# A change to a kernel

A Trainium2 kernel in raw Bass. Each change is traced through the code before it is run; then its result is given, and at the end why.

## The inputs

From the reference program:

~~~python
kernel_name = 'mk_metaformer_d4_conv_nchw256_r4_f77283'
~~~

The reference program's inputs, by name, type and shape:

~~~text
x: float32 [16, 64, 16, 16]
L0_conv_proj_w: float32 [64, 64]
L0_conv_proj_b: float32 [64]
L0_conv_emb: float32 [1024, 64]
L0_ffn_gate_w: float32 [64, 8]
L0_ffn_gate_b: float32 [8]
L0_ffn_W1: float32 [8, 64, 128]
L0_ffn_b1: float32 [8, 128]
L0_ffn_W2: float32 [8, 128, 64]
L0_ffn_b2: float32 [8, 64]
L1_conv_qkv_w0: float32 [192, 64]
L1_conv_qkv_b0: float32 [192]
L1_conv_qkv_w1: float32 [192, 64]
L1_conv_qkv_b1: float32 [192]
L1_conv_qkv_w2: float32 [192, 64]
L1_conv_qkv_b2: float32 [192]
L1_conv_proj_w: float32 [64, 64]
L1_conv_proj_b: float32 [64]
L1_ffn_router_w: float32 [8, 64]
L1_ffn_w1: float32 [8, 64, 64]
L1_ffn_b1: float32 [8, 64]
L1_ffn_w2: float32 [8, 64, 64]
L1_ffn_b2: float32 [8, 64]
L2_conv_W: float32 [64, 64]
L2_conv_bias: float32 [64]
L2_ffn_gate_w: float32 [64, 16]
L2_ffn_gate_b: float32 [16]
L2_ffn_w1: float32 [16, 64, 128]
L2_ffn_w2: float32 [16, 64, 128]
L2_ffn_w3: float32 [16, 128, 64]
L3_conv_conv_w: float32 [64, 64]
L3_conv_conv_b: float32 [64]
L3_conv_bn_gamma: float32 [64]
L3_conv_bn_beta: float32 [64]
L3_ffn_gate_w: float32 [64, 8]
L3_ffn_gate_b: float32 [8]
L3_ffn_W1: float32 [8, 64, 128]
L3_ffn_b1: float32 [8, 128]
L3_ffn_W2: float32 [8, 128, 64]
L3_ffn_b2: float32 [8, 64]
~~~

## The kernel

This version passes the check below. Parts that the changes do not touch are left out, as marked.

~~~python
from collections import namedtuple
from contextlib import ExitStack, contextmanager
import numpy as np
import concourse.bass as bass
from concourse import mybir
F32 = mybir.dt.float32
BF16 = mybir.dt.bfloat16
U32 = mybir.dt.uint32
ALU = mybir.AluOpType
ACT = mybir.ActivationFunctionType
AX = mybir.AxisListType.X
P = 128
# ... lines 13 to 15 left out
PLACES = SIDE * SIDE
# ... lines 17 to 34 left out
def weight_columns():
    at, where = 0, []
    for f in FFN:
        w = dict(up=at)
        at += f["E"] * f["H"]
        if f["gated"]:
            w["up2"] = at
            at += f["E"] * f["H"]
        w["gate"] = at
        at += f["E"]
        where.append(w)
    return where, at
# ... lines 47 to 53 left out
class Order:
    def __init__(self, eng, sem):
        self.eng, self.sem, self.base, self.n = eng, sem, 0, 0
    def step(self, ins):
        ins.then_inc(self.sem, 1)
        self.n += 1
        return self.base + self.n
    def then(self, ins):
        self.eng.wait_ge(self.sem, self.step(ins))
    def then_apart(self, ins, m):
        wait_apart(self.eng, m, self.sem, self.step(ins))
    @contextmanager
    def turns(self, count, per):
        start = self.base + self.n
        with self.eng.Fori(0, count) as i:
            self.base, self.n = i * per + start, 0
            yield i
            assert self.n == per, f"{self.n} steps a turn, not {per}"
        self.base, self.n = start + count * per, 0
# ... lines 73 to 80 left out
def ln_stats(dve, o, m, x, n, done):
    for j in range(n):
        ins = dve.bn_stats(m.stats[:, j, :], x[:, j, :])
    o.then_apart(ins, m)
    for j in range(n):
        ins = dve.bn_aggr(m.mv[:, j, :], m.stats[:, j, :])
    ins.then_inc(done, 1)
def ln_rstd(pool, o, m, n, eps, done):
    o.then(pool.tensor_scalar(m.veps[:, 0:n], m.mv[:, 0:n, 1], eps, 1.0, ALU.add, ALU.mult))
    pool.tensor_tensor(m.rstd[:, 0:n], m.veps[:, 0:n], m.minus_half[:, 0:n], ALU.pow).then_inc(done, 1)
def ln_apply(dve, o, m, x, n, done):
    o.then(dve.tensor_tensor(m.xc[:, 0:n, :], x, bcast(m.mv[:, 0:n, 0:1], [P, n, C]), ALU.subtract))
    dve.tensor_tensor(m.xn[:, 0:n, :], m.xc[:, 0:n, :], bcast(m.rstd[:, 0:n].unsqueeze(2), [P, n, C]),
# ... lines 94 to 110 left out
def load_rest(q, nc, m, s, d, next_pair):
# ... lines 112 to 116 left out
    for half in range(2):
        rows = slice(half * C, half * C + C)
        for f, (cfg, w) in enumerate(zip(FFN, WHERE)):
            E, H = cfg["E"], cfg["H"]
            ups = {0: [d.L0_ffn_W1], 1: [d.L1_ffn_w1], 2: [d.L2_ffn_w1, d.L2_ffn_w2], 3: [d.L3_ffn_W1]}[f]
            for key, up in zip(("up", "up2"), ups):
# ... lines 123 to 142 left out
    for slot, off in ((1, 0), (2, C), (3, 2 * C)):
        for (a, b), at, w, bias in (((0, 32), 0, d.L1_conv_qkv_w0, d.L1_conv_qkv_b0),
                                    ((56, 64), 32, d.L1_conv_qkv_w2, d.L1_conv_qkv_b2),
                                    ((32, 56), 40, d.L1_conv_qkv_w1, d.L1_conv_qkv_b1)):
            to = slice(at, at + b - a)
# ... lines 148 to 221 left out
def c0_scores(pe, m, s, g, j, b):
# ... lines 223 to 225 left out
    at = slice(b * 512 + j * P, b * 512 + (j + 1) * P)
    za, zb = m.xa[:, at], m.xb[:, at]
# ... lines 228 to 240 left out
    def turn(g, b, ahead=True):
# ... lines 242 to 303 left out
def c0_dve(dve, nc, m, s):
# ... lines 305 to 316 left out
    dve.memset(m.xfp[C:C + 1, :], 1.0)
    dve.memset(m.ot1[C:C + 1, :], 1.0)
    o.then(dve.memset(m.maxparts[:, :, :, :], 0.0))
    dve.memset(m.maxrest[:, :, :], 0.0).then_inc(s.padded, 1)
    dve.sem_inc(s.c0_read, 2)
    c0_dve_arrive(dve, o, m, s, 0, True)
    c0_dve_norm(dve, o, m, s, 0, True)
    c0_dve_first(dve, nc, m, s, o)
    def rest(g, b):
        dve.wait_ge(s.c0_z1, 2 * g + 1)
        dve.tensor_tensor(m.z_rest, m.ps[:, 4, :], m.xa[:, b * 512:b * 512 + 512], ALU.subtract).then_inc(s.c0_rest, 1)
    def third(g, b):
        dve.wait_ge(s.c0_z2, g + 1)
        z3 = m.xb[C:P, b * 512:b * 512 + 512]
        dve.tensor_tensor(z3, m.z_rest[C:P, :], z3, ALU.subtract).then_inc(s.c0_z, 1)
    rest(0, 0)
    third(0, 0)
    def argmax(g, j, first=False):
        wait_apart(dve, m, s.c0_scored, g * PT + j + 1)
        sc = m.ps[:, 2 * (j % 2):2 * (j % 2) + 2, :].rearrange("p a k -> p (a k)")
        n = o.step(dve.max(m.best[:, j, :], sc))
        dve.wait_ge(s.dve_order, n)
        if not first:
            wait_apart(dve, m, s.c0_gathered[j], g * 16)
        dve.max_index(m.code[:, j, :], m.best[:, j, :], sc).then_inc(s.c0_read, 1)
    def turn(g, b, first=False):
        c0_dve_arrive(dve, o, m, s, g + 1, False)
        argmax(g, 0, first)
        c0_dve_norm(dve, o, m, s, g + 1, False)
        argmax(g, 1, first)
        rest(g + 1, 1 - b)
        argmax(g, 2, first)
        third(g + 1, 1 - b)
        argmax(g, 3, first)
    turn(0, 0, True)
    with o.turns(PAIRS // 2 - 1, 2 * C0_STEPS) as i:
        turn(2 * i + 1, 1)
        turn(2 * i + 2, 0)
    for j in range(PT):
        argmax(PAIRS - 1, j)
C0_STEPS = 7
def c0_pool(pool, nc, m, s, d):
    o = m.pool_order
    pool.wait_ge(s.ones_rows, 1)
    wait_apart(pool, m, s.c0_mv, 1)
    ln_rstd(pool, o, m, PT, 1e-6, s.c0_rstd)
    def gather(g, j):
        wait_apart(pool, m, s.c0_read, 2 + g * PT + j + 1)
        pool.indirect_dma_start(m.zq[j][:, :], None, d.L0_conv_emb,
                                bass.IndirectOffsetOnAxis(ap=m.code[:, j, 0:1], axis=0))\
            .then_inc(s.c0_gathered[j], 16)
    def add(g):
        for j in range(PT):
            wait_apart(pool, m, s.c0_gathered[j], g * 16 + 16)
            x = m.X[:, bass.ds(g * PT + j, 1), :].rearrange("p a c -> p (a c)")
            ins = pool.tensor_tensor(x, x, m.zq[j][:, :], ALU.add)
        o.then(ins)
    def turn(g, first=False):
        cols = bass.ds(g * WCHUNK, WCHUNK)
        wait_apart(pool, m, s.c0_mv, g + 2)
        ln_rstd(pool, o, m, PT, 1e-6, s.c0_rstd)
        if not first:
            add(g - 1)
        gather(g, 0)
        pool.wait_ge(s.split_a, g + 1)
        pool.tensor_tensor(m.wrest[:, :], m.wall[:, cols], m.w1[:, cols], ALU.subtract).then_inc(s.split_r, 1)
        gather(g, 1)
        gather(g, 2)
        pool.wait_ge(s.split_b, g + 1)
        o.then(pool.tensor_tensor(m.w3[0:C, cols], m.wrest[0:C, :], m.w2[0:C, cols], ALU.subtract))
        gather(g, 3)
    turn(0, True)
    with o.turns(PAIRS - 2, 3) as g:
        turn(g + 1)
    add(PAIRS - 2)
    for j in range(PT):
        gather(PAIRS - 1, j)
    add(PAIRS - 1)
def ffn_counts(l):
    f = FFN[l]
# ... lines 397 to 406 stand in the diff
        pe.wait_ge(q.logits_read, sb + 1)
        t6 = m.ps[:, 6, :].bitcast(BF16)
        t7 = m.ps[:, 7, :].bitcast(BF16)
        for t in range(ST):
            pe.transpose(t6[:, t * P:(t + 1) * P], m.parts[:, t, 0:2, :], m.identb[:])
            ins = pe.transpose(t7[:, t * P:(t + 1) * P], m.parts[:, t, 1:3, :], m.identb[:])
        ins.then_inc(q.transposed, 1)
    def three(out, lhs, rhs, stop=True):
        for k, (a, b) in enumerate(zip(lhs, rhs)):
            ins = pe.matmul(out, a, b, start=(k == 0), stop=(k == 2 and stop))
        return ins
    def logits(sb):
        pe.wait_ge(q.xa, sb + 1)
        pe.wait_ge(q.xb, sb + 1)
        gate = slice(w["gate"], w["gate"] + E)
        for t in range(ST):
            a, b = m.xa[:, t * P:(t + 1) * P], m.xb[:, t * P:(t + 1) * P]
            ins = three(m.ps[:, 6, t * E:(t + 1) * E], (a, a, b), (m.w1[:, gate], m.w2[:, gate], m.w3[:, gate]))
        ins.then_inc(q.logits, 1)
    def hidden(sb, u):
        pe.wait_ge(q.act, sb * U + u + 1)
        g, half = u // 2, u % 2
        a, b = (x[:, half * HALF:(half + 1) * HALF] for x in (m.xa, m.xb))
        outs = ((w["up"], u % 4),) if not f["gated"] else ((w["up"], 2 * (u % 2)), (w["up2"], 2 * (u % 2) + 1))
        for at, bank in outs:
            cols = slice(at + g * P, at + (g + 1) * P)
            ins = three(m.ps[:, bank, :], (m.w1[:, cols], m.w2[:, cols], m.w3[:, cols]), (a, a, b))
        ins.then_inc(q.hidden, 1)
    def down(sb, e):
        g, i = e // per, e % per
        pe.wait_ge(q.act, free + sb * U + 2 * g + 2)
        pe.wait_ge(q.weighed, sb * E + e + 1)
        bank = 4 + e % 2
        if f["b2"]:
            pe.matmul(m.ps[:, bank, :], m.ones3[:, :], bcast(m.b2p[:, E2[l] + e, :].unsqueeze(1), [3, ST, C]),
                      start=True, stop=True)
        rows = slice(i * f["H"], (i + 1) * f["H"])
        for t in range(ST):
            ins = pe.matmul(m.ps[:, bank, t * C:(t + 1) * C], m.hid[rows, g % 2, t * P:(t + 1) * P],
                            m.down[l][rows, g, :], start=not f["b2"], stop=True, skip_group_check=f["b2"])
        ins.then_inc(q.down, 1)
    def turn(sb, ahead):
        for u in range(U):
            hidden(sb, u)
            g = u // 2
# ... lines 452 to 461 stand in the diff
            logits(sb + 1)
    transposes(0)
    logits(0)
    with pe.Fori(0, SUPERS - 1) as sb:
        turn(sb, True)
    turn(SUPERS - 1, False)
# ... lines 468 to 474 stand in the diff
            if not first:
                act.wait_ge(q.transposed, sb)
            act.activation(m.parts[:, :, 1, :], m.xn[:, :, :], ACT.Copy).then_inc(q.part1, 1)
        else:
            act.wait_ge(q.rest, sb + 1)
            act.activation(m.parts[:, :, 0, :], m.xc[:, :, :], ACT.Copy).then_inc(q.part2, 1)
    def evacuate(sb, first):
        act.wait_ge(q.transposed, sb + 1)
        if not first:
            act.wait_ge(q.hidden, sb * U)
        act.activation(m.xb[:, :], m.ps[:, 7, :].bitcast(BF16), ACT.Copy).then_inc(q.xb, 1)
    def exps(sb):
        act.wait_ge(q.below_max, sb + 1)
        act.activation(m.ex[:, 0:ST, 0:E + 1], m.below[:, 0:ST, 0:E + 1], ACT.Exp).then_inc(q.exps, 1)
    def unit(sb, u):
        g, half = u // 2, u % 2
        act.wait_ge(q.hidden, sb * U + u + 1)
        if half == 0:
            act.wait_ge(q.down, sb * E + (g + 1) * per)
        out = m.hid[:, g % 2, half * HALF:(half + 1) * HALF]
        if f["gated"]:
            act.wait_ge(q.act, sb * U + u + 1)
            act.activation(m.silu[:, half, :], m.ps[:, 2 * half, :], ACT.Silu).then_inc(q.silu, 1)
        else:
            bias = m.b1t[:, E1[l] + g:E1[l] + g + 1]
            act.activation(out, m.ps[:, u % 4, :], ACT.Gelu, bias=bias).then_inc(q.act, 1)
    def turn(sb, ahead):
        for g in range(G):
            unit(sb, 2 * g)
# ... lines 504 to 513 stand in the diff
    part(0, 1, True)
    evacuate(0, True)
    with act.Fori(0, SUPERS - 1) as sb:
        turn(sb, True)
    turn(SUPERS - 1, False)
def ffn_dve(dve, nc, m, s, l):
    f, q = FFN[l], s.ffn[l]
    E, G, per, U = ffn_counts(l)
    o = Order(dve, q.order)
    dve.sem_inc(q.weighed, 2)
    dve.sem_inc(q.logits_read, 1)
    def stats(sb):
        ln_stats(dve, o, m, m.X[:, bass.ds(sb * ST, ST), :], ST, q.mv)
    def norm(sb):
        dve.wait_ge(q.rstd, sb + 1)
        x = m.X[:, bass.ds(sb * ST, ST), :]
        ln_apply(dve, o, m, x, ST, q.xn)
        if f["keep"]:
            dve.wait_ge(q.xn, sb + 1)
            o.then(dve.tensor_tensor(x, x, m.xn[:, :, :], ALU.add))
    def rest(sb):
        dve.wait_ge(q.part1, sb + 1)
        dve.tensor_tensor(m.xc[:, :, :], m.xn[:, :, :], m.parts[:, :, 1, :], ALU.subtract).then_inc(q.rest, 1)
    def third(sb):
        dve.wait_ge(q.part2, sb + 1)
        dve.tensor_tensor(m.parts[:, :, 2, :], m.xc[:, :, :], m.parts[:, :, 0, :], ALU.subtract)\
            .then_inc(q.parts, 1)
    def evacuate(sb, first):
        dve.wait_ge(q.transposed, sb + 1)
        if not first:
            dve.wait_ge(q.hidden, sb * U)
        dve.tensor_copy(m.xa[:, :], m.ps[:, 6, :].bitcast(BF16)).then_inc(q.xa, 1)
    def router(sb):
        dve.wait_ge(q.logits, sb + 1)
        lg = m.lg[:, :, 0:E]
        raw = m.ps[:, 6, 0:ST * E].rearrange("p (t e) -> p t e", e=E)
        if f["gate_b"]:
            ins = dve.tensor_tensor(lg, raw, bcast(m.gate_b[l][:, :].unsqueeze(1), [P, ST, E]), ALU.add)
        else:
            ins = dve.tensor_copy(lg, raw)
        ins.then_inc(q.logits_read, 1)
        wait_apart(dve, m, q.logits_read, sb + 2)
        for t in range(ST):
            ins = dve.max(m.top[:, t, :], m.lg[:, t, 0:E])
        o.then(ins)
        dve.tensor_tensor(m.below[:, :, 0:E], lg, bcast(m.top[:, :, 0:1], [P, ST, E]), ALU.subtract)
        dve.tensor_tensor(m.below[:, :, E], m.top[:, :, 1], m.top[:, :, 0], ALU.subtract).then_inc(q.below_max, 1)
        for t in range(ST):
# ... lines 562 to 567 stand in the diff
                                    bcast(m.topf[:, :, k:k + 1], shape), ALU.is_equal)
        o.step(ins)
        dve.wait_ge(q.exps, sb + 1)
        o.then(dve.tensor_reduce(m.sums[:, :], m.ex[:, :, 0:E], AX, ALU.add))
        o.then(dve.reciprocal(m.prob[:, 0, :], m.sums[:, :]))
        o.then(dve.tensor_tensor(m.prob[:, 1, :], m.ex[:, :, E], m.prob[:, 0, :], ALU.mult))
        if f["renorm"]:
            o.then(dve.tensor_tensor(m.sums[:, :], m.prob[:, 0, :], m.prob[:, 1, :], ALU.add))
            if f["floor"] is not None:
                o.then(dve.tensor_scalar(m.sums[:, :], m.sums[:, :], f["floor"], None, ALU.max))
            o.then(dve.reciprocal(m.rsum[:, :], m.sums[:, :]))
            o.then(dve.tensor_tensor(m.prob[:, :, :], m.prob[:, :, :], bcast(m.rsum[:, :].unsqueeze(1), [P, 2, ST]),
                                     ALU.mult))
        for k in range(2):
            ins = dve.tensor_tensor(m.hit[:, k, :, 0:E], m.hit[:, k, :, 0:E],
                                    bcast(m.prob[:, k, :].unsqueeze(2), shape), ALU.mult)
        o.then(ins)
        o.then(dve.tensor_tensor(m.cw[:, :, 0:E], m.hit[:, 0, :, 0:E], m.hit[:, 1, :, 0:E], ALU.add))
    def gate(sb, u):
        g, half = u // 2, u % 2
        dve.wait_ge(q.silu, sb * U + u + 1)
        if half == 0:
            dve.wait_ge(q.down, sb * E + (g + 1) * per)
        dve.tensor_tensor(m.hid[:, g % 2, half * HALF:(half + 1) * HALF], m.silu[:, half, :],
                          m.ps[:, 2 * half + 1, :], ALU.mult).then_inc(q.act, 1)
    def weigh(sb, e):
        dve.wait_ge(q.down, 2 * per + sb * E + e + 1)
        dve.wait_ge(q.added, sb * E + e + 1)
        dve.tensor_tensor(m.prod[:, e % 2, :, :], m.ps[:, 4 + e % 2, :].rearrange("p (t c) -> p t c", c=C),
                          bcast(m.cw[:, :, e:e + 1], [P, ST, C]), ALU.mult).then_inc(q.weighed, 1)
# ... lines 598 to 620 stand in the diff
            evacuate(sb + 1, False)
    stats(0)
    norm(0)
    rest(0)
    third(0)
    evacuate(0, True)
    with o.turns(SUPERS - 1, FFN_STEPS[l]) as sb:
        turn(sb, True)
    turn(SUPERS - 1, False)
FFN_STEPS = [11, 16, 14, 11]
def ffn_pool(pool, nc, m, s, l):
    f, q = FFN[l], s.ffn[l]
    E, G, per, U = ffn_counts(l)
    o = Order(pool, q.pool_order)
    free = 2 if f["gated"] else 4
    pool.sem_inc(q.added, 2)
    pool.sem_inc(q.act, free)
    pool.sem_inc(q.down, 2 * per)
    def add(sb, e):
        x = m.X[:, bass.ds(sb * ST, ST), :]
        pool.wait_ge(q.weighed, 2 + sb * E + e + 1)
        wait_apart(pool, m, q.added, 2 + sb * E + e)
        pool.tensor_tensor(x, x, m.prod[:, e % 2, :, :], ALU.add).then_inc(q.added, 1)
    def rstd(sb):
        wait_apart(pool, m, q.mv, sb + 1)
# ... lines 646 to 653 stand in the diff
BANKS3 = 4 * 160 + 256 + 3 * 128
Q_PARTS = (0, 0, 0, 1, 1, 2)
K_PARTS = (0, 1, 2, 0, 1, 0)
SPLIT_ROWS = 6 * HD
BLOCKS = 5
LOW = 3
def row_parity(ap):
    return ap.rearrange("p (im a py x) -> p im py a x", im=2, py=2, x=SIDE)
def by_parity(ap):
    return ap.rearrange("p (im py a x) -> p im py a x", im=2, py=2, x=SIDE)
HEAD = [(0, 0, 0, 0, "near"), (0, 1, 0, 160, "near"), (0, 2, 0, 320, "near"), (1, 0, 1, 0, "near"),
        (1, 1, 1, 160, "all"), (1, 2, 2, 0, "rows"), (1, 3, 2, 128, "rows"), (1, 4, 2, 256, "rows")]
BANK_COLS = (480, 416, 384)
BANK_AT = (0, 480, 896)
def make_sel(pool, m, s):
    o = m.pool_order
    o.then(pool.memset(m.sel, 0.0))
    for side, parts in enumerate((Q_PARTS, K_PARTS)):
        for k, part in enumerate(parts):
            for half, first, n in ((0, 0, LOW), (1, LOW, HEADS - LOW)):
                src = m.ident[:, side * C + first * HD:side * C + (first + n) * HD]
                ins = pool.tensor_copy(m.sel[:, side, part, 0:n, half * C + k * HD:half * C + (k + 1) * HD],
                                       src.rearrange("p (n d) -> p n d", d=HD))
    o.step(ins)
def c1_pe(pe, nc, m, s):
    pe.sem_inc(s.c1_o, 2)
    def tokens(p):
        pe.wait_ge(s.c1_xn, p + 1)
        wait_apart(pe, m, s.c1_max, 4 * p + 1)
        for t in range(PT):
            ins = pe.transpose(m.ps[0:C, 0, t * P:(t + 1) * P], m.xn[:, t, :], m.ident[:])
        ins.then_inc(s.c1_nt, 1)
    def queries_keys(p):
        pe.wait_ge(s.c1_xf, p + 1)
        pe.matmul(m.ps[:, 1, :], m.wqk[:, :], m.xf[:, :], start=True, stop=True).then_inc(s.c1_qk, 1)
    def values_of_tokens(p):
        for t in range(PT):
            cols = slice(t * P, (t + 1) * P)
            for x, a, b in ((m.xf, 0, 40), (m.xfp, 40, 64)):
                ins = pe.matmul(m.ps[:, 0, t * C + a:t * C + b], x[:, cols], m.wv[:, a:b], start=True, stop=True)
        ins.then_inc(s.c1_v, 1)
    def spread(p):
        pe.wait_ge(s.c1_part3, p + 1)
        for b in range(BLOCKS):
            for side, (read, done) in enumerate(((s.c1_qs, s.c1_selq), (s.c1_ks, s.c1_selk))):
                pe.wait_ge(read, BLOCKS * p + b + 1)
                out = m.ps[:, 1 + side, :]
                if b < 2:
                    for k in range(3):
                        ins = pe.matmul(out, m.sel[:, side, k, b, :], m.qkp[:, k, :], start=(k == 0), stop=(k == 2))
                    ins.then_inc(done, 1)
                    continue
                if b == 2:
                    for k in range(3):
                        pe.matmul(out[0:C, :], m.sel[:, side, k, b, 0:C], m.qkp[:, k, :],
                                  start=(k == 0), stop=(k == 2))
                for im in range(2):
                    for k in range(3):
                        ins = pe.matmul(out[C:P, im * PLACES:(im + 1) * PLACES], m.sel[:, side, k, b, C:P],
                                        row_parity(m.qkp[:, k, :])[:, im], start=(k == 0), stop=(k == 2))
                ins.then_inc(done, 1)
    def logits(first_bank, stationary, moving, rows, i):
        for b, (n, at) in enumerate(zip(BANK_COLS, (None, MASK_AT["near"], MASK_AT["rows"]))):
            mask = m.mask[:, i * MASK_TILE:(i + 1) * MASK_TILE]
            if b == 1:
                rhs = mask[:, 0:416]
            else:
                kind, w = (("near", 160), None, ("rows", 128))[b]
                rhs = bcast(mask[:, MASK_AT[kind]:MASK_AT[kind] + w].unsqueeze(1), [P, 3, w])
            pe.matmul(m.ps[:, first_bank + b, 0:n], m.identb[:, :], rhs, start=True, stop=True)
        for half, block, b, col, kind in HEAD:
            r = slice(C * half, C * half + rows)
            w = WIDTH[kind]
            lo = dict(near=i * (PLACES - 160), rows=i * P, all=0)[kind]
            ins = pe.matmul(m.ps[:, first_bank + b, col:col + w],
                            stationary(r, block, slice(i * P, (i + 1) * P)), moving(r, block, slice(lo, lo + w)),
                            start=False, stop=True, skip_group_check=True)
        return ins
    def of_image(x, im):
        return lambda r, b, c: x[r, b, im * PLACES + c.start:im * PLACES + c.stop]
# ... lines 734 to 757 left out
    def weigh(p, im):
# ... lines 759 to 763 left out
        for i in range(2):
            for h, (_, _, b, col, kind) in enumerate(HEAD):
# ... lines 766 to 776 left out
                elif kind == "rows":
# ... lines 778 to 831 left out
def c1_act(act, nc, m, s):
    for sem in (s.c1_p, s.c1_ot_read, s.c1_ks):
        act.sem_inc(sem, 1)
    def exps(p, n):
# ... lines 836 to 838 left out
        for b, (k, at) in enumerate(zip(BANK_COLS, BANK_AT)):
            ins = act.activation(m.pt[:, n, at:at + k], m.ps[:, 3 + b, 0:k], ACT.Exp)
# ... lines 841 to 849 left out
        for py in range(2):
# ... lines 851 to 870 left out
        for py in range(2):
# ... lines 872 to 901 left out
def c1_dve(dve, nc, m, s):
# ... lines 903 to 905 left out
    def stats(p):
        ln_stats(dve, o, m, m.X[:, bass.ds(p * PT, PT), :], PT, s.c1_mv)
    def norm(p, first=False):
        dve.wait_ge(s.c1_rstd, p + 1)
        if not first:
            dve.wait_ge(s.c1_nt, p)
        ln_apply(dve, o, m, m.X[:, bass.ds(p * PT, PT), :], PT, s.c1_xn)
    def rest(p):
        dve.wait_ge(s.c1_part1, p + 1)
        dve.tensor_tensor(m.qk_rest, m.ps[:, 1, :], m.qkp[:, 0, :], ALU.subtract).then_inc(s.c1_rest, 1)
        dve.wait_ge(s.c1_part2, p + 1)
        dve.tensor_tensor(m.qkp[:, 2, :], m.qk_rest, m.qkp[:, 1, :], ALU.subtract).then_inc(s.c1_part3, 1)
# ... lines 918 to 930 left out
    def with_padding(p, im):
# ... lines 932 to 939 left out
        for half, first, n in ((0, 0, LOW), (1, LOW, HEADS - LOW)):
            at = half * C + SPLIT_ROWS
            ins = dve.tensor_copy(m.maxes[:, t, 0:n, at:at + 3], m.maxparts[:, :, first:first + n, :])
        ins.then_inc(s.c1_m, 1)
    def q2(p, im):
# ... lines 945 to 947 left out
        for i in range(2):
            at = im * PLACES + i * P
            mt = m.ps[:, 6 + i, :].bitcast(BF16)[:, 0:BLOCKS * P].rearrange("p (b q) -> p b q", b=BLOCKS)
            ins = dve.tensor_tensor(m.q2[:, :, i * P:(i + 1) * P], m.qs[:, :, at:at + P], mt, ALU.add)
# ... lines 952 to 968 left out
    def turn(p, behind, ahead):
        maxima(p, 0)
        if ahead:
            stats(p + 1)
# ... lines 973 to 976 left out
        if ahead:
            norm(p + 1)
# ... lines 979 to 985 left out
        if ahead:
            rest(p + 1)
# ... lines 988 to 990 left out
    stats(0)
    norm(0, True)
    rest(0)
# ... lines 994 to 1003 left out
def c1_pool(pool, nc, m, s):
# ... lines 1005 to 1007 left out
    def rstd(p):
        wait_apart(pool, m, s.c1_mv, p + 1)
        ln_rstd(pool, o, m, PT, 1e-6, s.c1_rstd)
# ... lines 1011 to 1015 left out
    rstd(0)
    vals(0)
    with o.turns(PAIRS - 1, 1) as p:
        rstd(p + 1)
        vals(p + 1)
def c2_pe(pe, nc, m, s):
# ... lines 1022 to 1033 left out
    def turn(p, ahead):
        pe.wait_ge(s.c2_xf, p + 2)
        pe.wait_ge(s.c2_relu, 2 * p + 1)
        for im in range(2):
            for i in range(2):
                at = im * PLACES
                ins = pe.matmul(m.ps[:, 3 + im, i * PLACES:(i + 1) * PLACES],
                                m.xf[0:C, at + i * P:at + (i + 1) * P], m.xf[0:C, at:at + PLACES],
# ... lines 1042 to 1089 left out
def c2_dve(dve, nc, m, s):
# ... lines 1091 to 1093 left out
    def stats(p):
        ln_stats(dve, o, m, m.X[:, bass.ds(p * PT, PT), :], PT, s.c2_mv)
    def norm(p, first=False):
        dve.wait_ge(s.c2_rstd, p + 1)
        if not first:
            dve.wait_ge(s.c2_nt, p)
        ln_apply(dve, o, m, m.X[:, bass.ds(p * PT, PT), :], PT, s.c2_xn)
        dve.wait_ge(s.c2_xn, p + 1)
        o.then(dve.tensor_tensor(m.xc[:, 0:PT, :], m.xn[:, 0:PT, :], m.xn[:, 0:PT, :], ALU.mult))
        o.then(dve.tensor_reduce(m.n2[:, 0:PT], m.xc[:, 0:PT, :], AX, ALU.add))
        o.then(dve.tensor_scalar(m.n2[:, 0:PT], m.n2[:, 0:PT], 1e-30, None, ALU.max))
        if not first:
            dve.wait_ge(s.c2_inv, 2 * p + 1)
            dve.wait_ge(s.c2_nq, p)
        o.then(dve.reciprocal(m.rn2[:, :], m.n2[:, 0:PT]))
        dve.tensor_tensor(m.diag, bcast(m.ident[:, :].unsqueeze(1), [P, PT, P]),
                          bcast(m.rn2[:, :].unsqueeze(2), [P, PT, P]), ALU.mult).then_inc(s.c2_diag, 1)
# ... lines 1111 to 1118 left out
    def turn(p, ahead):
        if ahead:
            stats(p + 1)
        inverses(p)
        if ahead:
            norm(p + 1)
# ... lines 1125 to 1133 left out
    stats(0)
    norm(0, True)
# ... lines 1136 to 1241 left out
def c3_dve(dve, nc, m, s):
# ... lines 1243 to 1245 left out
    def stats(p):
        ln_stats(dve, o, m, m.X[:, bass.ds(p * PT, PT), :], PT, s.c3_mv)
# ... lines 1248 to 1252 left out
    def first(p, behind, ahead):
# ... lines 1254 to 1256 left out
        dve.tensor_tensor(xn, m.xc[:, 0:PT, :], bcast(m.rstd[:, 0:PT].unsqueeze(2), [P, PT, C]), ALU.mult)\
            .then_inc(s.c3_xn, 1)
        if ahead:
            stats(p + 1)
# ... lines 1261 to 1267 left out
    stats(0)
# ... lines 1269 to 1366 left out
FFN_SEMS = ["mv", "rstd", "xn", "part1", "rest", "part2", "parts", "transposed", "xa", "xb", "logits",
# ... lines 1368 to 1381 left out
def program(nc, d, out):
    with ExitStack() as ctx:
        m = Memory()
        def sb(name, shape, dt=F32):
# ... lines 1386 to 1403 left out
        m.stats = sb("stats", [P, ST, 6])
        m.mv = sb("mv", [P, ST, 2])
        m.veps = sb("veps", [P, ST])
        m.rstd = sb("rstd", [P, ST])
# ... lines 1408 to 1436 left out
        m.parts = sb("parts", [P, ST, 3, C], BF16)
# ... lines 1438 to 1444 left out
        m.qkp = m.parts[:, :, :, :].rearrange("p t k c -> p (t k c)").rearrange("p (k n) -> p k n", k=3)
        m.qk_rest = m.xa[:, :].bitcast(F32)
        m.z_rest = m.parts[:, :, :, :].rearrange("p t k c -> p (t k c)")[:, 0:1024].bitcast(F32)
# ... lines 1448 to 1604 left out
def attention_tables():
    mask = np.zeros((P, MASK_COLS), np.float32)
    padn = np.zeros((P, 2, HEADS), np.float32)
    for t in range(2):
        for r in range(P):
            for (ks, dil, heads), (kind, lo) in zip(RANGES, (("near", 0), ("rows", 1), ("all", 2))):
# ... lines 1611 to 1637 left out
def constants():
# ... lines 1639 to 1641 left out
    for half in range(2):
        at = half * C + SPLIT_ROWS
        minus_rows[at:at + 3] = -1.0
# ... lines 1645 to 1668 left out
~~~

## The check

Each version is built for the chip and then run in the instruction-level simulator with its race detector on. The run must end, and the outputs must be finite and agree with the reference within bounds. A version can fail by a data race, a semaphore race, a deadlock, NaN or inf, wrong values, a read of memory that it has not written, or a refusal by the build. The simulator fills memory that was never written with NaN and refuses most reads of bytes that still belong to an earlier tile.

## Change 1, to the kernel above

~~~diff
--- before.py
+++ after.py
@@ -397,10 +397,10 @@
     per = P // f["H"]
     G = f["E"] // per
     return f["E"], G, per, 2 * G
+AHEAD = {4: ((0, 1, 2, 2), (2, 3), 3), 8: ((1, 2, 3, 4), (3, 4), 5), 16: ((3, 4, 6, 8), (5, 7), 10)}
 def ffn_pe(pe, nc, m, s, l):
     f, w, q = FFN[l], WHERE[l], s.ffn[l]
     E, G, per, U = ffn_counts(l)
-    ahead_at = min(4, G - 1)
     free = 2 if f["gated"] else 4
     def transposes(sb):
         pe.wait_ge(q.parts, sb + 1)
@@ -452,10 +452,8 @@
             if u % 2 and g > 0:
                 for i in range(per):
                     down(sb, (g - 1) * per + i)
-            if u % 2 and g == ahead_at - 1 and ahead and G > 4:
+            if u % 2 and g == AHEAD[G][2] and ahead:
                 transposes(sb + 1)
-        if ahead and G <= 4:
-            transposes(sb + 1)
         for i in range(per):
             down(sb, (G - 1) * per + i)
         if ahead:
@@ -468,7 +466,6 @@
 def ffn_act(act, nc, m, s, l):
     f, q = FFN[l], s.ffn[l]
     E, G, per, U = ffn_counts(l)
-    flat = m.parts
     def part(sb, k, first):
         if k == 0:
             act.wait_ge(q.xn, sb + 1)
@@ -504,10 +501,9 @@
             unit(sb, 2 * g + 1)
             if g == 0:
                 exps(sb)
-            if ahead and g == min(2, G - 3):
-                part(sb + 1, 0, False)
-            if ahead and g == min(3, G - 2):
-                part(sb + 1, 1, False)
+            for k in range(2):
+                if ahead and g == AHEAD[G][1][k]:
+                    part(sb + 1, k, False)
         if ahead:
             evacuate(sb + 1, False)
     part(0, 0, True)
@@ -562,6 +558,7 @@
             ins = dve.max_index(m.topi[:, t, :], m.top[:, t, :], m.lg[:, t, 0:E])
         o.then(ins)
         o.then(dve.tensor_copy(m.topf[:, :, :], m.topi[:, :, 0:2]))
+    def combine(sb):
         shape = [P, ST, E]
         for k in range(2):
             ins = dve.tensor_tensor(m.hit[:, k, :, 0:E], bcast(m.iota[:, 0:E].unsqueeze(1), shape),
@@ -598,23 +595,22 @@
     def turn(sb, ahead):
         if not f["gated"]:
             router(sb)
-        pieces = [lambda: stats(sb + 1), lambda: norm(sb + 1), lambda: rest(sb + 1), lambda: third(sb + 1)]
+            combine(sb)
+        steps = (stats, norm, rest, third)
         for g in range(G):
             if f["gated"]:
                 gate(sb, 2 * g)
                 gate(sb, 2 * g + 1)
                 if g == 0:
                     router(sb)
+                if g == 1:
+                    combine(sb)
             if g > 0:
                 for i in range(per):
                     weigh(sb, (g - 1) * per + i)
-            if ahead:
-                if G > 4:
-                    if g < 4:
-                        pieces[g]()
-                elif g < 2:
-                    pieces[2 * g]()
-                    pieces[2 * g + 1]()
+            for step, at in zip(steps, AHEAD[G][0]):
+                if ahead and g == at:
+                    step(sb + 1)
         for i in range(per):
             weigh(sb, (G - 1) * per + i)
         if ahead:
@@ -646,8 +642,9 @@
         ln_rstd(pool, o, m, ST, 1e-5, q.rstd)
     rstd(0)
     with o.turns(SUPERS - 1, 1) as sb:
-        rstd(sb + 1)
         for e in range(E):
+            if e == AHEAD[G][0][0] * per:
+                rstd(sb + 1)
             add(sb, e)
     for e in range(E):
         add(SUPERS - 1, e)
~~~

### Trace

1. Hunks in order.
   - New table `AHEAD`, keyed by G (4, 8, 16): DVE groups for stats/norm/rest/third, ACT groups for the two parts, and the PE group for `transposes`. `ahead_at` goes.
   - PE `turn`: `transposes(sb+1)` moves to `g == AHEAD[G][2]` (banks 6, 7; waits `parts`, `logits_read`).
   - ACT: the unused name `flat` goes; `part` moves (writes `m.parts`, waits `xn`, `transposed`, `rest`).
   - DVE: `router` is split; `combine` starts at the `hit` compare. Gated layers run it at g=1. The four steps move.
   - Pool: `rstd(sb+1)` moves into the add loop at `e == AHEAD[G][0][0] * per`.

2. Names. Do the removed or split names leave a reader behind? `ahead_at` was read only in PE `turn`, and `flat` nowhere in `ffn_act`, which is printed whole. `combine` uses `shape`, defined inside it, plus E, f, o, m, q from `ffn_dve`. `lg` and `raw` are used only in `router`. `steps` holds functions called with `sb + 1` at trace time. A G outside 4, 8, 16 would raise a key error. The FFN table is left out, so the G values are not seen.

3. Step counts. `o.turns(SUPERS - 1, FFN_STEPS[l])` asserts the count per turn. Each turn still has one router, one combine, one stats and one norm, so the sum is only permuted. In Pool, `per=1`: the condition holds for exactly one e. G=4 gives e=0, G=8 gives e=per, G=16 gives e=3·per, all below E=G·per. One `o.then` inside `ln_rstd` makes one step.

4. Router split in a gated layer. What lives across the gap: `topf`, `below`, `ex`. The gap holds weighs of no group (g=0), stats if G=4 (`m.stats`, `m.mv`, separate allocations), and gates 2 and 3 (`hid`, `silu`, banks). `topf` is waited for by `o.then`. `ex` is written by ACT after `below_max` and read after `dve.wait_ge(q.exps, sb + 1)`. The next `below` write is in router(sb+1), after combine(sb) has waited for `exps`, so ACT's read is over. The next `exps` needs that later `below_max`, after the `ex` readers finished through `o.then`. `cw` is written with `o.then` before the first `weigh` at g=1, because `combine` stands above `if g > 0`.

5. Can combine at g=1 block? DVE does gate(2), gate(3) first. gate(3) needs silu 3, hence hidden(3), whose wait needs gate(1) (initial free=2). ACT runs `exps` after unit 1, needing router at g=0, which follows gates 0 and 1. PE at u=3 then issues down of group 0; with per above 2 it needs weighs of that group, which DVE reaches after combine. gate(2)'s `down` wait, with the initial `2 * per`, needs only the previous turn's downs. Nothing loops back.

6. G=4 schedule, middle turn. DVE: stats 0, norm 1, rest and third both at 2. ACT: part 0 at g=2, part 1 at g=3. PE: transposes at g=3, after down of group 2, the same point as the old placement after the loop.
   - norm at g=1 waits `rstd`; Pool runs it at e=0, waiting only on `mv` from g=0.
   - ACT part 0 follows units 4, 5 and waits `xn`; it comes from DVE g=1.
   - DVE rest at g=2 waits part 0: units 4, 5 need hidden 4, 5, and in the gated case gates 2, 3, done at g=1. Downs needed by unit 4 are those of group 0.
   - DVE third at g=2 waits part 1, after units 6 and 7. unit 6 needs downs through group 1, issued by PE at u=5; these need weighs through 2·per−3, and DVE weighs groups 0 and 1 before third. hidden(7) needs, gated, gate(5), issued at g=2 before rest; ungated, unit 3.
   Is down of group 2 a trap? With per=4, its last e needs weighs through 3·per−3=9, but DVE, held in third, has weighed only through 7. hidden(7) precedes that down at u=7, so ACT still reaches part 1, third finishes, and DVE weighs on.

7. G=8. DVE (1,2,3,4), ACT (3,4), PE 5. Norm at DVE 2 feeds part 0 at ACT 3; that feeds rest at DVE 3. Rest feeds part 1 at ACT 4; that feeds third at DVE 4. Gated: DVE gates 6, 7 stand before rest, and ACT units 6, 7 stand before part 0, so neither starves the other. Units 8, 9 need gates 6, 7 (done at g=3) and downs through group 2, issued by PE at u=7. Transposes at u=11 come after hidden(11) and down of group 4; that down needs units or gates 8, 9 and weighs through 5·per−3, made by DVE at g=4 and g=5, after third. PE then finds `parts` raised.

8. G=16. Norm at DVE 4, part 0 at ACT 5, rest at DVE 6, part 1 at ACT 7, third at DVE 8, transposes at PE 10. Each consumer's group is above its producer's. ACT may stand at g=5 for `xn`, while DVE at g=4 needs only silu through 9.

9. Pool move. At e=at0·per it waits `mv` from stats at g=at0. To get there DVE weighs group at0−1, needing adds through at0·per−3 (`added` starts at 2), all before `rstd` in Pool's order. Norm then waits `rstd`, and Pool needs nothing further from DVE. `veps` and `rstd` reuse: the `mv` wait follows stats(sb+1), after norm(sb) waited for the earlier `rstd`, so the earlier Pool `pow` is complete. The consuming multiply precedes stats on DVE's FIFO queue, and `q.xn` has released ACT, whose part 1 later frees DVE in third(sb).

10. Buffers of the moved steps. `parts[:, :, 1]` is overwritten after `act.wait_ge(q.transposed, sb)` with sb+1, so transposes(sb) have finished. `xc` and `xn` are rewritten by norm(sb+1) after third(sb) waited `part2`, which follows ACT's reads. Its own subtract and `rest` read are behind stats' `then_apart` on DVE's order counter. X[sb+1] in norm is another slice from Pool's X[sb].

11. Banks 6 and 7. Transposes(sb+1) wait `logits_read` at sb+2, raised by router(sb)'s read of bank 6. The read of bank 7 ended before logits(sb), which waited `xb`. The Trainium skill's PSUM page makes two engines in one bank and quadrant a collision, so this guard matters; it is intact. `xa` and `xb` are rewritten only after `hidden` reaches the full turn.

12. Last turn: `ahead` is False, so no moved step, part or transposes is issued, and Pool's last loop has no `rstd`. Matching counts.

13. Forecast. No cycle, lost ordering or changed value follows from the printed lines. The riskiest place is third at g=2 for G=4 waiting on ACT g=3; it closes on hidden(7) standing before the downs in `turn`. The residual risk is the unseen FFN table and any aliasing in the left-out memory lines. The version is expected to pass.

Verdict before the run: it passes the check (chance of passing: 88 in 100).

### Result

The version passed the check.

## Why change 1 passed

A near version deadlocked:

~~~text
DeadlockException: Deadlock detected!
simulate(): machine quiescent with 18 timeline(s) still parked — deadlock:
  Core 0: DVE waits for PL, PL waits for DVE.
  The program has branches, so an instruction said to be still to come may never run.
  Core 0: DVE is stuck at I-6872 (TensorTensor, kernel.py:593): ffn0_added (Sem229) is 2 and must be >= 3. PL I-8435 (TensorTensor, kernel.py:639) would add 1, but comes 7 instructions after I-8422, where PL is stuck; 31 more instructions would add to it.
  Core 0: PL is stuck at I-8422 (EventSemaphore, just before kernel.py:89): ffn0_mv (Sem212) is 1 and must be >= 2. DVE I-6942 (BNStatsAggregate, kernel.py:86) would add 1, but c
~~~

From that version to this one:

~~~diff
--- before.py
+++ after.py
@@ -643,6 +643,7 @@
     rstd(0)
     with o.turns(SUPERS - 1, 1) as sb:
-        rstd(sb + 1)
         for e in range(E):
+            if e == AHEAD[G][0][0] * per:
+                rstd(sb + 1)
             add(sb, e)
     for e in range(E):
~~~

The riskiest place is Pool's `rstd(sb + 1)`, which waits for the `q.mv` raised by `stats(sb + 1)`. Change 1 moves `stats` from group 0 to `AHEAD[G][0][0]`: 1 for G=8, 3 for G=16. DVE therefore runs `weigh` for the earlier groups first. `weigh(sb, e)` waits for `q.added` at `sb * E + e + 1`; with the initial 2, it needs Pool's adds through e−2.

The near version keeps `rstd(sb + 1)` ahead of the add loop. Its message shows the cycle: Pool is stuck with `ffn0_mv` at 1, needing 2, and DVE with `ffn0_added` at 2, needing 3. The 3 is `weigh(0, 2)`: the two credits cover e=0 and e=1, and no add has run. `stats(1)` lies behind that weigh.

The passing version has `if e == AHEAD[G][0][0] * per:` before `rstd(sb + 1)`. Pool first makes at0·per adds, where at0 is the stats group. DVE's weighs before `stats` need adds only through at0·per−3, and the adds Pool makes need only weighs that DVE issues before `stats`. Both sides advance.

The kernel before the change was protected by `pieces[0]` running at g=0, before any weigh of the turn. The rule comes from the code's waits and the message: a wait must not stand ahead of increments that its own producer needs first.

On a chip. No chip run of this version is shown, and a pass in the simulator leaves that open.

The trace in hindsight. Step 9 decided it: it counts the adds that DVE needs before `stats` and finds them ahead of `rstd` in Pool's order. Step 3 places that `rstd` at one e per turn.

Step 7 is partly false: "made by DVE at g=4 and g=5, after third". In `turn` the weighs stand before the `for step, at` loop, so group 3's weighs at g=4 precede third; only group 4's at g=5 follow it. That no cycle closes still holds. That PE "then finds `parts` raised" follows only for per above 2, since with per of 2 or less 5·per−3 falls in group 3 or earlier; PE may then wait on `parts`, which does no harm.

Step 2 left the FFN table open. The pass settles that every G used is a key of `AHEAD`, and that the step counts asserted by `turns` hold. The doubt about aliasing in left-out memory lines produced no reported fault in that run.

To carry over. When a producer step is moved later on one engine, check each consumer's wait on another engine: the increments the producer's engine needs before the step must not sit behind that wait. Count the initial semaphore credits to find the first instruction that would stall.
